# A change to a kernel

A Trainium2 kernel in raw Bass. Each change is traced through the code before it is run; then its result is given, and at the end why.

## The inputs

From the reference program:

~~~python
kernel_name = 'mk_vit_tower_postln_d2_tok_img1024_r4_4a0c2b'
~~~

The reference program's inputs, by name, type and shape:

~~~text
x: float32 [128, 3, 96, 96]
L0_tok_pixel_masks: float32 [4, 1, 168, 168]
L0_tok_conv_w: float32 [256, 3, 14, 14]
L0_tok_class_emb: float32 [256]
L0_tok_la_ln_q_g: float32 [256]
L0_tok_la_ln_q_b: float32 [256]
L0_tok_la_wq: float32 [256, 256]
L0_tok_la_ln_kv_g: float32 [256]
L0_tok_la_ln_kv_b: float32 [256]
L0_tok_la_wkv: float32 [256, 512]
L0_tok_la_proj_w: float32 [256, 256]
L0_tok_la_proj_b: float32 [256]
L0_tok_ga_ln_q_g: float32 [256]
L0_tok_ga_ln_q_b: float32 [256]
L0_tok_ga_wq: float32 [256, 256]
L0_tok_ga_ln_kv_g: float32 [256]
L0_tok_ga_ln_kv_b: float32 [256]
L0_tok_ga_wkv: float32 [256, 512]
L0_tok_ga_proj_w: float32 [256, 256]
L0_tok_ga_proj_b: float32 [256]
L0_tok_mod_w: float32 [256, 256]
L0_tok_mod_b: float32 [256]
L0_attn_Wq: float32 [256, 256]
L0_attn_bq: float32 [256]
L0_attn_Wk: float32 [256, 256]
L0_attn_bk: float32 [256]
L0_attn_Wv: float32 [256, 256]
L0_attn_bv: float32 [256]
L0_attn_Wo: float32 [256, 256]
L0_attn_bo: float32 [256]
L0_attn_gamma: float32 [256]
L0_attn_beta: float32 [256]
L0_ffn_router_W: float32 [256, 8]
L0_ffn_router_b: float32 [8]
L0_ffn_ln_g: float32 [8, 256]
L0_ffn_ln_b: float32 [8, 256]
L0_ffn_W1: float32 [8, 256, 1024]
L0_ffn_b1: float32 [8, 1024]
L0_ffn_W2: float32 [8, 1024, 256]
L0_ffn_b2: float32 [8, 256]
L1_attn_Wq: float32 [256, 512]
L1_attn_Wkv: float32 [256, 1024]
L1_attn_Wo: float32 [512, 256]
L1_ffn_Wg: float32 [256, 16]
L1_ffn_bg: float32 [16]
L1_ffn_W1: float32 [16, 256, 1024]
L1_ffn_b1: float32 [16, 1024]
L1_ffn_W2: float32 [16, 1024, 256]
L1_ffn_b2: float32 [16, 256]
~~~

## The kernel

This version passes the check below. Parts that the changes do not touch are left out, as marked.

~~~python
from contextlib import ExitStack
import concourse.bass as bass
from concourse import mybir
ALU = mybir.AluOpType
ACT = mybir.ActivationFunctionType
AX = mybir.AxisListType
F32 = mybir.dt.float32
I32 = mybir.dt.int32
U32 = mybir.dt.uint32
P = 128
STAGE = 99
def reuse(w, p, per):
# ... lines 13 to 15 left out
class Steps:
    def __init__(self, eng, sem):
        self.eng, self.sem, self.n = eng, sem, 0
# ... lines 19 to 22 left out
    def mark(self, ins):
        ins.then_inc(self.sem, 1)
        self.n = self.n + 1
        return self.n
    def after(self, n):
        self.eng.wait_ge(self.sem, n)
    def loop(self, base, trip, per):
        self.n = base + trip * per
def build_program(nc, x, conv_w, class_emb, tok_vecs, la_wq, la_wkv, la_proj_w, la_proj_b, ga_wq, ga_wkv,
# ... lines 32 to 35 left out
    C, _, PS, _ = conv_w.shape
    assert B == P and C == 2 * P
# ... lines 38 to 42 left out
    T = NW + 1
# ... lines 44 to 56 left out
    H1 = 8
    INNER = a1_wq.shape[1]
    D1 = INNER // H1
    KI = INNER // P
# ... lines 61 to 64 left out
    assert CAP < SLOT and F0 == f1_w1.shape[2]
# ... lines 66 to 70 left out
    with ctx:
        def sb(name, shape, dt=F32):
            return ctx.enter_context(nc.sbuf_tensor(name, shape, dt))
        def sem(name):
            return ctx.enter_context(nc.semaphore(name))
        IMG = CH * ROWS * IW
        AR = 45400
        arena = sb("arena", [P, AR])
        top = {}
        def at(off, size, pat=None, /, **kw):
            a = arena[:, off:off + size]
            return a.rearrange(pat, **kw) if pat else a
        img = at(0, IMG, "p (c i j) -> p c i j", c=CH, i=ROWS)
        o = IMG
        packed = at(o, 2 * KP, "p (s k) -> p s k", s=2); o += 2 * KP
        patchT = at(o, 2 * NCH * P, "p (s k n) -> p s k n", s=2, k=NCH); o += 2 * NCH * P
        pe_raw = at(o, NP * C, "p (n c) -> p n c", n=NP); o += NP * C
        xhat = at(o, NP * C, "p (n c) -> p n c", n=NP); o += NP * C
        kvw = at(o, NP * 2 * C, "p (n c) -> p n c", n=NP)
        convw_raw = at(o, KC * KP, "p (h k) -> p h k", h=KC)
        vec_raw = at(o + KC * KP, C)
        b1_raw = at(o + KC * KP + C, F0); o += NP * 2 * C
        kvnT = at(o, 2 * KC * P, "p (s k n) -> p s k n", s=2, k=KC); o += 2 * KC * P
        redT = at(o, KC * P, "p (k n) -> p k n", k=KC); o += KC * P
        q_sb = at(o, C); o += C
        agg = at(o, NW * C, "p (n c) -> p n c", n=NW); o += NW * C
        redb = at(o, NW * C, "p (n c) -> p n c", n=NW); o += NW * C
        red = at(o, C); o += C
        redhat = at(o, C); o += C
        convT = at(o, NCH * C, "p (k c) -> p k c", k=NCH); o += NCH * C
        def wt(n):
            nonlocal o
            a = at(o, KC * n, "p (k n) -> p k n", k=KC)
            o += KC * n
            return a
        wq_s, wkv_s, proj_s, gwq_s, gwkv_s, gproj_s, mod_s = wt(C), wt(2 * C), wt(C), wt(C), wt(2 * C), wt(C), wt(C)
        assert o <= AR, o
        o = 0
        a0w_s = at(0, KC * 3 * C, "p (k n) -> p k n", k=KC); o += KC * 3 * C
        a0wo_s = at(o, KC * C, "p (k n) -> p k n", k=KC); o += KC * C
        qkv0 = at(o, T * 3 * C, "p (t n) -> p t n", t=T); o += T * 3 * C
        prod0 = at(o, T * C, "p (s c) -> p s c", s=T); o += T * C
        weighted0 = [prod0, qkv0[:, :, 0:C], qkv0[:, :, C:2 * C]]
        local = at(o, NW * C, "p (n c) -> p n c", n=NW); o += NW * C
        lhat = at(o, NW * C, "p (n c) -> p n c", n=NW); o += NW * C
        gkv = at(o, NW * 2 * C, "p (n c) -> p n c", n=NW); o += NW * 2 * C
        gprod = at(o, NW * C, "p (n c) -> p n c", n=NW); o += NW * C
        gagg = at(o, C); o += C
        residual = at(o, T * C, "p (t c) -> p t c", t=T); o += T * C
        yln = at(o, T * C, "p (t c) -> p t c", t=T); o += T * C
        assert o <= 16384, o
        PAIR = 2 * KC * F0
        up_at = [0, 2 * PAIR, 4 * PAIR]
        down_at = [o_ + PAIR for o_ in up_at]
        aggT = at(16384, KC * NW * P, "p (k n) -> p k n", k=KC)
        w1_0 = [at(16384 + i * 2 * KC * F0, KC * F0, "p (k f) -> p k f", k=KC) for i in range(2)]
        w2_0 = [at(16384 + i * 2 * KC * F0 + KC * F0, FC * C, "p (f c) -> p f c", f=FC) for i in range(2)]
        o = 24576
        hB = at(o, T * C, "p (t c) -> p t c", t=T)
        squares = at(o, 2 * INNER); o += T * C
# ... lines 131 to 138 stand in the diff
        assert o - down_at[3] >= PAIR
        up_at.append(o)
        a1w_s = at(o, KC * 3 * INNER, "p (k n) -> p k n", k=KC); o += KC * 3 * INNER
        a1wo_s = at(o, KI * C, "p (k n) -> p k n", k=KI); o += KI * C
        assert o <= IMG + 2 * KP + 2 * NCH * P + 2 * NP * C + NP * 2 * C, o
        assert o - up_at[3] >= PAIR
        w1_1 = [at(i, PAIR, "p (e k f) -> p e k f", e=2, k=KC) for i in up_at]
        w2_1 = [at(i, PAIR, "p (e f c) -> p e f c", e=2, f=FC) for i in down_at]
# ... lines 147 to 152 stand in the diff
        SLOTS1 = 4
        xrow = at(o, SLOTS1 * C, "p (s c) -> p s c", s=SLOTS1); o += SLOTS1 * C
        xTs = at(o, SLOTS1 * KC * P, "p (s k n) -> p s k n", s=SLOTS1, k=KC); o += SLOTS1 * KC * P
        h_sb = at(o, F0); o += F0
        hb = at(o, F0); o += F0
        hTs = at(o, FC * P, "p (f n) -> p f n", f=FC); o += FC * P
        y_sb = at(o, SLOTS1 * C, "p (s c) -> p s c", s=SLOTS1); o += SLOTS1 * C
        b2_r = at(o, SLOTS1 * C, "p (s c) -> p s c", s=SLOTS1); o += SLOTS1 * C
        yg = at(o, 2 * T * C, "p (k t c) -> p k t c", k=2, t=T); o += 2 * T * C
        assert o <= AR, o
        rows_sb = sb("rows_sb", [P, 3 * C + 3 * C + 3 * C + C + E0 + E1])
        o = 0
        def row(n):
            nonlocal o
            o += n
            return rows_sb[:, o - n:o]
        projb_r, gprojb_r, modb_r, bqkv_r, bo_r, gamma_r, beta_r, cls_r, rb_r, bg_r = (
            row(C), row(C), row(C), row(3 * C), row(C), row(C), row(C), row(C), row(E0), row(E1))
        ident = sb("ident", [P, P])
        ones_sb = sb("ones_sb", [P, P])
        upper = sb("upper", [P, P])
        vecT = sb("vecT", [P, KC, 24])
        b1T = sb("b1T", [P, FC, 24])
        eps_sb = sb("eps_sb", [P, 1])
        gq_sb = sb("gq_sb", [P, C])
        stats = sb("stats", [P, NP, 6])
        mv = sb("mv", [P, NP, 2])
        sd = sb("sd", [P, NP])
        rs = sb("rs", [P, NP])
        sc = sb("sc", [P, NP, H8])
        ex = sb("ex", [P, NP, H8])
        hx = sb("hx", [P, 4, H8])
        zeros = sb("zeros", [P, C])
        S0 = sb("S0", [P, T, H0, T])
        S1 = sb("S1", [P, T, H1, T])
        hs = sb("hs", [P, 3, T * H0])
        ssq = sb("ssq", [P, T, 2 * H1])
        rnorm = sb("rnorm", [P, T, 2 * H1])
        neg16 = sb("neg16", [P, 1])
        rw_s = sb("rw_s", [P, KC, E0])
        wg_s = sb("wg_s", [P, KC, E1])
        iota_e = sb("iota_e", [P, E1])
        iota_t = sb("iota_t", [1, NT0 + 1])
        trash = sb("trash", [P, T])
        lg = sb("lg", [P, T, E1])
        lg2 = sb("lg2", [P, T, E1])
        best = sb("best", [P, T, 8])
        besti = sb("besti", [P, T, 8], U32)
        bestf = sb("bestf", [P, T, 2])
        oh = sb("oh", [P, 2, T, E1])
# ... lines 203 to 219 left out
        bank = [ctx.enter_context(nc.psum_tensor(f"bank{i}", [P, 512], F32)) for i in range(8)]
        b_top, b_tail, b_conv, b_kvT, b_kv, b_q = bank[0], bank[1], bank[2:4], bank[4], bank[5:7], bank[7]
        b_turn, b_mm = bank[0:2], bank[2:6]
        b_x, b_h, b_hT, b_y = bank[0], bank[1:3], bank[3:5], bank[5]
        convw_loaded = sem("convw_loaded")
        img_rows = [sem(f"img_rows{i}") for i in range(CS)]
        vecs_loaded = sem("vecs_loaded")
        cls_loaded = sem("cls_loaded")
        gwq_loaded = sem("gwq_loaded")
        tokw_loaded = sem("tokw_loaded")
        rows_loaded = sem("rows_loaded")
        consts_made = sem("consts_made")
        setup_turned = sem("setup_turned")
        setup_copied = sem("setup_copied")
        patch_packed = sem("patch_packed")
        patch_turned = sem("patch_turned")
        patchT_ready = sem("patchT_ready")
        conv_ready = sem("conv_ready")
        conv_copied = sem("conv_copied")
        var_ready = sem("var_ready")
        std_ready = sem("std_ready")
        xhat_ready = sem("xhat_ready")
        kvn_turned = sem("kvn_turned")
        kvnT_ready = sem("kvnT_ready")
        kv_ready = sem("kv_ready")
        kv_copied = sem("kv_copied")
        redhat_ready = sem("redhat_ready")
        red_turned = sem("red_turned")
        redT_ready = sem("redT_ready")
        q_ready = sem("q_ready")
        q_copied = sem("q_copied")
        scores_shifted = sem("scores_shifted")
        exps_ready = sem("exps_ready")
        agg_ready = sem("agg_ready")
        dve_step = sem("dve_step")
        act_step = sem("act_step")
        pool_step = sem("pool_step")
        turned = sem("turned")
        turned_copied = sem("turned_copied")
        product_ready = sem("product_ready")
        product_read = sem("product_read")
        rows_ready = sem("rows_ready")
        out_stored = sem("out_stored")
        a0w_loaded = sem("a0w_loaded")
        a1w_loaded = sem("a1w_loaded")
        gatew_loaded = sem("gatew_loaded")
        scratch_zeroed = sem("scratch_zeroed")
        logits_shifted = sem("logits_shifted")
        attn_exps = sem("attn_exps")
        squares_ready = sem("squares_ready")
# ... lines 270 to 275 stand in the diff
            def __init__(self, name, slots, scatters):
                self.slots = slots
                def s(what):
                    return sem(f"{name}_{what}")
                self.scattered = s("scattered")
                self.scatters = scatters
                self.x_loaded = [s(f"x_loaded{i}") for i in range(slots)]
                self.w1_loaded = [s(f"w1_loaded{i}") for i in range(slots)]
                self.w2_loaded = [s(f"w2_loaded{i}") for i in range(slots)]
                self.x_turned = s("x_turned")
                self.xT_ready = s("xT_ready")
                self.up_ready = s("up_ready")
                self.h_copied = s("h_copied")
                self.h_turned = s("h_turned")
                self.biased = s("biased")
                self.active = s("active")
                self.down_ready = s("down_ready")
                self.y_ready = s("y_ready")
                self.cur_ready = s("cur_ready")
                self.y_stored = [s(f"y_stored{i}") for i in range(slots)]
                self.y_free = s("y_free")
        ff0, ff1 = Ffn("ff0", 2, 2 * T), Ffn("ff1", SLOTS1, T)
        block = ctx.enter_context(nc.Block())
        def norm_n(which, t):
            first = NW * 4 + 3
            if which == 0:
                return first + (2 * t - 1 if t else 0)
            return first + (2 * t + 2 if t < T - 1 else 2 * T - 1)
        PRODUCTS_1 = 3 * NW + 1 + 2 * T + T + T + 1
        OUT_1 = PRODUCTS_1 + 4 * T
        TURNED_0 = 4 * NW + 2
        TURNED_1 = TURNED_0 + 3 * T
        N_VEC, N_TOKW, N_ROWS = 12, 6, 11
        N_CONST = 11
        R0 = 2 * NW + 1
        N_OUT = R0 + 2 + 6 * T
        def tiles(eng, lo, hi, slots, body):
            trips = (hi - 1 - lo) // slots
            if trips:
                with eng.Fori(0, trips) as i:
                    for s in range(slots):
                        body(i * slots + lo + s, s, i + lo // slots)
            for j in range(lo + trips * slots, hi):
                body(j, j % slots, j // slots)
        @block.sync
        def _(sp):
            sp.dma_start(convw_raw, conv_w.rearrange("(h p) c i j -> p h (c i j)", p=P)).then_inc(convw_loaded, 16)
            def image_rows(wr, pr):
                r = (wr * CS + pr) * PS
                if wr:
# ... lines 326 to 351 left out
            for dst in (xs0, xs1):
                n = dst.shape[0] // P
                sp.dma_start(dst.rearrange("(n p) c -> p n c", p=P), zeros[:, :].unsqueeze(1).to_broadcast([P, n, C]))\
# ... lines 355 to 360 left out
            sp.dma_start(a1w_s[:, :, 0:INNER], a1_wq.rearrange("(k p) n -> p k n", p=P)).then_inc(a1w_loaded, 16)
            sp.dma_start(a1w_s[:, :, INNER:3 * INNER], a1_wkv.rearrange("(k p) n -> p k n", p=P)).then_inc(a1w_loaded, 16)
# ... lines 363 to 405 left out
            if STAGE >= 3:
# ... lines 407 to 416 left out
            if STAGE >= 5:
# ... lines 418 to 428 left out
                for t in range(T):
                    sp.wait_ge(rows_ready, N_OUT - T + t + 1)
                    sp.dma_start(out[:, t, :], hA[:, t, :]).then_inc(out_stored, 16)
                sp.wait_ge(out_stored, 16 * T)
            if STAGE in (2, 3, 4):
                sp.wait_ge(rows_ready, [0, 0, R0 + 2 * T, R0 + 1 + 3 * T, R0 + 1 + 5 * T][STAGE])
                sp.dma_start(out, [0, 0, hB, hA, hB][STAGE]).then_inc(out_stored, 16)
                sp.wait_ge(out_stored, 16)
            if STAGE == 1:
                sp.wait_ge(rows_ready, 10)
# ... lines 439 to 441 left out
        def _(pool):
# ... lines 443 to 445 left out
                               pattern=[[-1, P]], channel_multiplier=1).then_inc(consts_made, 1)
            step(pool.memset(upper[:, :], 1.0))
            pool.affine_select(out=upper[:, :], in_=upper[:, :], compare_op=ALU.is_gt, fill=0.0, base=0,
                               pattern=[[1, P]], channel_multiplier=-1).then_inc(consts_made, 1)
            pool.memset(ones_sb[:, :], 1.0).then_inc(consts_made, 1)
            pool.memset(eps_sb[:, :], LN_EPS).then_inc(consts_made, 1)
            pool.memset(neg16[:, :], -16.0).then_inc(consts_made, 1)
            pool.memset(zeros[:, :], 0.0).then_inc(consts_made, 1)
            pool.memset(S0[:, :, :, :], -1e30).then_inc(consts_made, 1)
            pool.iota(iota_e[:, :], [[1, E1]], base=0, channel_multiplier=0,
                      allow_small_or_imprecise_dtypes=True).then_inc(consts_made, 1)
            pool.iota(iota_t[:, :], [[1, NT0 + 1]], base=0, channel_multiplier=0,
                      allow_small_or_imprecise_dtypes=True).then_inc(consts_made, 1)
            pool.iota(trash[:, :], [[P, T]], base=E1 * SLOT, channel_multiplier=1,
                      allow_small_or_imprecise_dtypes=True).then_inc(consts_made, 1)
            pool.iota(tile_starts[:, :], [[P, T]], base=0, channel_multiplier=0,
                      allow_small_or_imprecise_dtypes=True).then_inc(consts_made, 1)
            with pool.Fori(0, G) as wr:
                with pool.Fori(0, G) as wc:
                    w = wr * G + wc
                    for p in range(NP):
                        pr, pc = divmod(p, CS)
                        pool.wait_ge(img_rows[pr], wr * 16 + 16)
                        pool.wait_ge(patch_turned, reuse(w, p, NP))
                        src = img[:, :, bass.ds(wr * (CS * PS) + pr * PS, PS), bass.ds(wc * (CS * PS) + pc * PS, PS)]
                        pool.tensor_copy(packed[:, p % 2, :].rearrange("p (c i j) -> p c i j", c=CH, i=PS), src)\
                            .then_inc(patch_packed, 1)
            def store_tiles(ff, ys, count):
                n = ff.slots
                def store(j, s, i):
                    if not isinstance(j, int) or j:
                        pool.wait_ge(ff.y_stored[(s - 1) % n], i * 16 + (16 if s else 0))
                        pool.sem_inc(ff.y_free, 1)
                    pool.wait_ge(ff.y_ready, j + 1 + n)
                    pool.dma_start(ys[bass.ds(j * P, P), :], y_sb[:, s, :]).then_inc(ff.y_stored[s], 16)
                for j in range(n):
                    store(j, j, 0)
                tiles(pool, n, count, n, store)
                pool.wait_ge(ff.y_stored[(count - 1) % n], (count - 1) // n * 16 + 16)
            if STAGE >= 3:
                for ff in (ff0, ff1):
                    pool.sem_inc(ff.y_free, ff.slots)
                pool.wait_ge(slots_ready, 1)
                pool.wait_ge(scratch_zeroed, 32)
                for k in range(2):
                    for t in range(T):
                        pool.indirect_dma_start(xs0, bass.IndirectOffsetOnAxis(ap=slotu[:, k, t:t + 1], axis=0),
                                                hX[:, t, :], None).then_inc(ff0.scattered, 16)
                store_tiles(ff0, ys0, NT0)
                for t in range(T):
# ... lines 496 to 501 stand in the diff
                    pool.indirect_dma_start(xs1, bass.IndirectOffsetOnAxis(ap=slotu[:, 0, t:t + 1], axis=0),
                                            hB[:, t, :], None).then_inc(ff1.scattered, 16)
                store_tiles(ff1, ys1, NPAIR)
                for t in range(T):
                    pool.indirect_dma_start(yg[:, 0, t, :], None, ys1,
                                            bass.IndirectOffsetOnAxis(ap=gslotu[:, t:t + 1], axis=0)).then_inc(gathered[t], 16)
        @block.tensor
        def _(pe):
            pe.wait_ge(consts_made, N_CONST)
            pe.wait_ge(convw_loaded, 16)
            for k in range(NCH):
                kn = P if k < NCH - 1 else KT
                if k >= 2:
                    pe.wait_ge(setup_copied, k - 1)
                for h in range(KC):
                    ins = pe.transpose(bank[k % 2][0:kn, h * P:(h + 1) * P], convw_raw[:, h, k * P:k * P + kn], ident[:, :])
                ins.then_inc(setup_turned, 1)
            pe.wait_ge(setup_copied, NCH)
            for s in (patch_turned, conv_ready, kv_ready):
                pe.sem_inc(s, CREDIT)
            for ff in (ff0, ff1):
                for s in (ff.x_turned, ff.up_ready, ff.h_turned, ff.down_ready):
                    pe.sem_inc(s, ff.slots)
            def turn_patch(w, p):
                g = w * NP + p
                pe.wait_ge(patch_packed, g + 1)
                pe.wait_ge(patchT_ready, g + 1)
                for k in range(NCH - 1):
                    pe.transpose(b_top[:, k * P:(k + 1) * P], packed[:, p % 2, k * P:(k + 1) * P], ident[:, :])
                pe.transpose(b_tail[0:KT, 0:P], packed[:, p % 2, (NCH - 1) * P:KP], ident[:, :]).then_inc(patch_turned, 1)
            def project_patch(w, p):
                pe.wait_ge(patchT_ready, w * NP + p + 2)
                pe.wait_ge(conv_copied, reuse(w, p, NP))
                for k in range(NCH):
                    kn = P if k < NCH - 1 else KT
                    ins = pe.matmul(b_conv[p % 2][:, 0:C], patchT[0:kn, p % 2, k, :], convT[0:kn, k, :],
                                    start=(k == 0), stop=(k == NCH - 1))
                ins.then_inc(conv_ready, 1)
            def turn_normed(w, p):
                g = w * NP + p
                pe.wait_ge(xhat_ready, g + 2)
                pe.wait_ge(kvnT_ready, g + 1)
                for k in range(KC):
                    ins = pe.transpose(b_kvT[:, k * P:(k + 1) * P], xhat[:, p, k * P:(k + 1) * P], ident[:, :])
                ins.then_inc(kvn_turned, 1)
            def key_value(w, p):
                pe.wait_ge(kvnT_ready, w * NP + p + 2)
                pe.wait_ge(kv_copied, reuse(w, p, NP))
                for k in range(KC):
# ... lines 551 to 619 left out
            def project(xt, t, w_s, lo, hi, copied, chunks=KC, bias=None):
# ... lines 621 to 623 left out
                if n >= 4:
                    pe.wait_ge(product_read, n - 3)
# ... lines 626 to 648 left out
            for n in range(NW):
                pe.wait_ge(rows_ready, n + 1)
# ... lines 651 to 653 left out
            for n in range(NW):
                pe.wait_ge(rows_ready, NW + n + 1)
# ... lines 656 to 659 left out
            pe.wait_ge(product_read, 2 * NW)
# ... lines 661 to 666 left out
            pe.wait_ge(rows_ready, 2 * NW + 1)
# ... lines 668 to 672 left out
            pe.wait_ge(product_read, 3 * NW + 5)
# ... lines 674 to 677 left out
            assert n_turn[0] == TURNED_0
            for t in range(T):
                pe.wait_ge(rows_ready, R0 + t + 1)
# ... lines 681 to 685 left out
            if STAGE < 3:
                return
            def rank(rhs_own, rhs_all, width, totals=None):
                m = n_mm[0]
                n_mm[0] += 1
                pe.wait_ge(product_read, m - 3)
# ... lines 692 to 772 left out
            for t in range(T):
                pe.wait_ge(rows_ready, R0 + T + t + 1)
# ... lines 775 to 779 left out
            pe.wait_ge(rows_ready, R0 + 2 * T + 1)
            rank(msum[:, :, 0:E0], mcum[:, :, 0:E0], T * E0, (mcum[:, T - 1, 0:E0], msum[:, T - 1, 0:E0]))
            pe.wait_ge(product_read, n_mm[0])
# ... lines 783 to 785 left out
            if STAGE < 4:
                return
            pe.wait_ge(rows_ready, R0 + 1 + 2 * T + 1)
            turn_rows(hA[:, 0, :])
            pe.wait_ge(a1w_loaded, 48)
            for t in range(T):
                if t + 1 < T:
                    pe.wait_ge(rows_ready, R0 + 1 + 2 * T + t + 2)
                    turn_rows(hA[:, t + 1, :])
                for i in range(2):
                    project(XT, t, a1w_s, i * INNER, (i + 1) * INNER, n + t + 1)
            for t in range(T):
                project(XT, t, a1w_s, 2 * INNER, 3 * INNER, n + t + 1)
            n += T
            assert n_turn[0] == TURNED_1
            for t in range(T):
                pe.wait_ge(rows_ready, R0 + 1 + 3 * T + t + 1)
# ... lines 803 to 807 left out
            if STAGE < 5:
                return
            for t in range(T):
                pe.wait_ge(rows_ready, R0 + 1 + 4 * T + t + 1)
# ... lines 812 to 815 left out
            pe.wait_ge(rows_ready, R0 + 1 + 5 * T + 1)
            rank(msum[:, 0, :], None, E1)
            pe.wait_ge(product_read, n_mm[0])
# ... lines 819 to 821 left out
        def _(act):
# ... lines 823 to 828 left out
            for s in (conv_copied, kv_copied):
                act.sem_inc(s, CREDIT)
            for s in (patchT_ready, kvnT_ready):
                act.sem_inc(s, 1)
            for ff in (ff0, ff1):
                for s in (ff.xT_ready, ff.h_copied):
                    act.sem_inc(s, ff.slots)
                act.sem_inc(ff.active, ff.slots * 2)
# ... lines 837 to 946 left out
            for i in range(T + 2):
# ... lines 948 to 951 left out
                if STAGE >= 3:
# ... lines 953 to 960 left out
            if STAGE < 3:
# ... lines 962 to 1008 left out
            n_std, n_mm = 4 * NW + 2 + 2 * T + 2, [PRODUCTS_1]
            def product_copied(dst):
# ... lines 1011 to 1013 left out
                act.activation(dst, b_mm[n % 4][:, :], ACT.Copy).then_inc(product_read, 1)
            std(0, 1, n_std)
            std(1, 2, n_std + 1)
            if STAGE < 4:
# ... lines 1018 to 1021 left out
            def squared(t):
                for h in range(2 * H1):
                    own = slice(h * D1, (h + 1) * D1)
                    ins = act.activation(squares[:, own], qkv1[:, t, own], ACT.Square, accum_out=ssq[:, t, h:h + 1])
                return ins
            for t in range(T):
# ... lines 1028 to 1034 left out
                for i in range(2):
                    product_copied(qkv1[:, t, i * INNER:(i + 1) * INNER])
                act.wait_ge(product_read, n_mm[0])
                if t >= 2:
                    squared(t - 2)
            for t in range(T):
                product_copied(qkv1[:, t, 2 * INNER:3 * INNER])
# ... lines 1042 to 1046 left out
            act.activation(S1[:, :, :, :], S1[:, :, :, :], ACT.Exp, scale=16.0, bias=neg16[:, 0:1]).then_inc(attn_exps, 1)
# ... lines 1048 to 1050 left out
            if STAGE < 5:
# ... lines 1052 to 1061 left out
        def _(dve):
# ... lines 1063 to 1066 left out
            def normed(dst, src, i):
                return dve.tensor_scalar(dst, src, mv[:, i, 0:1], rs[:, i:i + 1], ALU.subtract, ALU.mult)
# ... lines 1069 to 1074 left out
            dve.sem_inc(xhat_ready, 1)
            dve.sem_inc(agg_ready, 1)
            for ff in (ff0, ff1):
                for s in (ff.cur_ready, ff.y_ready):
                    dve.sem_inc(s, ff.slots)
                dve.sem_inc(ff.biased, ff.slots * 2)
# ... lines 1081 to 1085 left out
            def weigh_values(w):
                dve.wait_ge(exps_ready, w + 1)
                step(dve.tensor_reduce(hx[:, 1, :], ex[:, :, :].rearrange("p n h -> p h n"), AX.X, ALU.add))
                step(dve.reciprocal(hx[:, 2, :], hx[:, 1, :]))
                step(dve.tensor_tensor(ex[:, :, :], ex[:, :, :], hx[:, 2, :].unsqueeze(1).to_broadcast([P, NP, H8]), ALU.mult))
                vals = kvw[:, :, C:2 * C]
                step(dve.tensor_tensor(vals.rearrange("p n (h d) -> p n h d", h=H8), vals.rearrange("p n (h d) -> p n h d", h=H8),
                                       ex[:, :, :].unsqueeze(3).to_broadcast([P, NP, H8, DH]), ALU.mult))
            def sum_values(w):
                vals = kvw[:, :, C:2 * C]
                dve.tensor_reduce(agg[:, bass.ds(w, 1), :].rearrange("p a c -> p (a c)"), vals.rearrange("p n c -> p c n"),
                                  AX.X, ALU.add).then_inc(agg_ready, 1)
            def window(w, first=False):
# ... lines 1099 to 1114 left out
                step(dve.tensor_reduce(redhat, pe_raw.rearrange("p n c -> p c n"), AX.X, ALU.add))
                finish(6, w)
                step(dve.tensor_scalar(red, redhat, 1.0 / NP, None, ALU.mult))
# ... lines 1118 to 1124 left out
                for lo, hi in ((0, 4), (4, NP - 1), (NP - 1, NP)):
                    dve.wait_ge(kv_copied, w * NP + hi + CREDIT)
                    keys = kvw[:, lo:hi, 0:C]
                    step(dve.tensor_tensor(keys, keys, q_sb.unsqueeze(1).to_broadcast([P, hi - lo, C]), ALU.mult))
                    step(dve.tensor_reduce(sc[:, lo:hi, :],
                                           keys.rearrange("p n (h d) -> p n h d", h=H8), AX.X, ALU.add))
                step(dve.tensor_reduce(hx[:, 0, :], sc[:, :, :].rearrange("p n h -> p h n"), AX.X, ALU.max))
                dve.tensor_tensor(sc[:, :, :], sc[:, :, :], hx[:, 0, :].unsqueeze(1).to_broadcast([P, NP, H8]),
# ... lines 1133 to 1148 left out
            for n in range(NW):
                b = product()
                dve.tensor_tensor(local[:, n, :], b[:, 0:C], redb[:, n, :], ALU.add).then_inc(product_read, 1)
                dve.wait_ge(product_read, n + 1)
                dve.bn_stats(stats[:, n, :], local[:, n, :]).then_inc(rows_ready, 1)
            dve.wait_ge(rows_ready, NW)
# ... lines 1155 to 1157 left out
            for n in range(NW):
                b = product()
                dve.tensor_tensor(hA[:, n, :], b[:, 0:C], modb_r, ALU.add).then_inc(product_read, 1)
            rstd(0, NW, NW * 4 + 2)
            for n in range(NW):
                normed(lhat[:, n, :], local[:, n, :], n).then_inc(rows_ready, 1)
            for n in range(NW):
                b = product()
                scored = step.mark(dve.tensor_tensor(gprod[:, n, :], b[:, 0:C], gq_sb[:, :], ALU.mult))
                dve.tensor_copy(gkv[:, n, C:2 * C], b[:, C:2 * C]).then_inc(product_read, 1)
                step.after(scored)
                ins = dve.tensor_reduce(sc[:, n, :], gprod[:, n, :].rearrange("p (h d) -> p h d", h=H8), AX.X, ALU.add)
            step(ins)
            dve.wait_ge(product_read, 3 * NW)
            step(dve.tensor_reduce(hx[:, 0, :], sc[:, 0:NW, :].rearrange("p n h -> p h n"), AX.X, ALU.max))
            dve.tensor_tensor(sc[:, 0:NW, :], sc[:, 0:NW, :], hx[:, 0, :].unsqueeze(1).to_broadcast([P, NW, H8]),
                              ALU.subtract).then_inc(scores_shifted, 1)
            dve.wait_ge(exps_ready, NW + 1)
            step(dve.tensor_reduce(hx[:, 1, :], ex[:, 0:NW, :].rearrange("p n h -> p h n"), AX.X, ALU.add))
            step(dve.reciprocal(hx[:, 2, :], hx[:, 1, :]))
            step(dve.tensor_tensor(ex[:, 0:NW, :], ex[:, 0:NW, :], hx[:, 2, :].unsqueeze(1).to_broadcast([P, NW, H8]), ALU.mult))
            step(dve.tensor_tensor(gprod.rearrange("p n (h d) -> p n h d", h=H8),
                                   gkv[:, :, C:2 * C].rearrange("p n (h d) -> p n h d", h=H8),
                                   ex[:, 0:NW, :].unsqueeze(3).to_broadcast([P, NW, H8, DH]), ALU.mult))
            dve.tensor_reduce(gagg, gprod.rearrange("p n c -> p c n"), AX.X, ALU.add).then_inc(rows_ready, 1)
            dve.wait_ge(rows_ready, 2 * NW + 1)
            step(dve.tensor_tensor(gprod[:, 0, :], cls_r, gprojb_r, ALU.add))
            def read_product(dst, row_):
                b = product()
                width = dst.free_size()
                if row_ is None:
                    dve.tensor_copy(dst, b[:, 0:width]).then_inc(product_read, 1)
                else:
                    dve.tensor_tensor(dst, b[:, 0:width], row_, ALU.add).then_inc(product_read, 1)
# ... lines 1192 to 1194 left out
            def spread(a, n, where):
                shape = list(a.shape)
                shape.insert(where, n)
                return a.unsqueeze(where).to_broadcast(shape)
            def scores0(t):
                dve.wait_ge(product_read, n_mm[0])
                pr = prod0[:, 0:t + 1, :]
                step(dve.tensor_tensor(pr, qkv0[:, 0:t + 1, C:2 * C], spread(qkv0[:, t, 0:C], t + 1, 1), ALU.mult))
                step(dve.tensor_reduce(S0[:, t, :, 0:t + 1].rearrange("p h s -> p s h"),
                                       pr.rearrange("p s (h d) -> p s h d", h=H0), AX.X, ALU.add))
# ... lines 1205 to 1207 left out
            dve.tensor_tensor(hA[:, NW, :], b[:, 0:C], gprod[:, 0, :], ALU.add).then_inc(product_read, 1)
# ... lines 1209 to 1213 left out
            step(dve.tensor_reduce(hs[:, 0, :], flat0, AX.X, ALU.max))
            dve.tensor_tensor(flat0, flat0, spread(hs[:, 0, :], T, 2), ALU.subtract).then_inc(logits_shifted, 1)
            dve.wait_ge(attn_exps, 1)
            step(dve.tensor_reduce(hs[:, 1, :], flat0, AX.X, ALU.add))
            step(dve.reciprocal(hs[:, 2, :], hs[:, 1, :]))
            step(dve.tensor_tensor(flat0, flat0, spread(hs[:, 2, :], T, 2), ALU.mult))
            for t in range(T):
# ... lines 1221 to 1223 left out
                ins = dve.tensor_tensor(pr[:, 0:t + 1, :].rearrange("p s (h d) -> p s h d", h=H0),
                                        qkv0[:, 0:t + 1, 2 * C:3 * C].rearrange("p s (h d) -> p s h d", h=H0),
                                        spread(S0[:, t, :, 0:t + 1].rearrange("p h s -> p s h"), D0, 3), ALU.mult)
# ... lines 1227 to 1229 left out
                ins.then_inc(rows_ready, 1)
            n_std = [NW * 4 + 2]
            dve.tensor_tensor(residual, hA, spread(beta_r, T, 1), ALU.add)
            banks = []
            for i in range(1, T + 3):
                ta, tb, tc = i - 1, i - 2, i - 3
                has_a, has_b, has_c = ta < T, 0 <= tb < T, 0 <= tc
                if has_c:
                    dve.wait_ge(std_ready, norm_n(1, tc))
                    inv_c = step.mark(dve.reciprocal(rs[:, tc:tc + 1], sd[:, tc:tc + 1]))
                if has_b:
                    dve.wait_ge(std_ready, norm_n(0, tb))
                    inv_b = step.mark(dve.reciprocal(rs[:, tb:tb + 1], sd[:, tb:tb + 1]))
                    centred = step.mark(dve.scalar_tensor_tensor(yln[:, tb, :], banks[tb][:, 0:C], mv[:, tb, 0:1], gamma_r,
                                                                 ALU.subtract, ALU.mult))
                if has_c:
                    step.after(inv_c)
                    normed(hB[:, tc, :], yln[:, tc, :], tc).then_inc(rows_ready, 1)
                if has_b:
                    step.after(centred)
                    summed = step.mark(dve.scalar_tensor_tensor(yln[:, tb, :], yln[:, tb, :], rs[:, tb:tb + 1],
                                                                residual[:, tb, :], ALU.mult, ALU.add))
                if has_a:
                    banks.append(product())
                    stats_a = step.mark(dve.bn_stats(stats[:, ta, :], banks[ta][:, 0:C]))
                if has_b:
                    step.after(summed)
                    stats_b = step.mark(dve.bn_stats(stats[:, tb, :], yln[:, tb, :]))
                if has_a:
                    step.after(stats_a)
                    dve.bn_aggr(mv[:, ta, :], stats[:, ta, :]).then_inc(var_ready, 1)
                if has_b:
                    step.after(stats_b)
                    dve.bn_aggr(mv[:, tb, :], stats[:, tb, :]).then_inc(var_ready, 1)
                    dve.sem_inc(product_read, 1)
            n_std[0] += 2 * T
            if STAGE < 3:
                return
            dve.wait_ge(rows_ready, R0 + 2 * T)
# ... lines 1269 to 1276 left out
            dve.wait_ge(product_read, n_mm[0])
# ... lines 1278 to 1285 left out
            step(dve.tensor_tensor(oh[:, :, :, 0:E0], spread(spread(iota_e[:, 0:E0], T, 1), 2, 1),
                                   spread(bestf[:, :, :].rearrange("p t k -> p k t"), E0, 3), ALU.is_equal))
# ... lines 1288 to 1294 left out
            dve.sem_inc(rows_ready, 1)
            n_std[0] += 1
            rstd(0, T, n_std[0])
            for t in range(T):
                ins = normed(hX[:, t, :], hB[:, t, :], t)
            step(ins)
            b = product()
            step(dve.tensor_tensor(full[:, :, :], spread(b[:, 256:256 + E0], T, 2), spread(tile_starts[:, :], E0, 1), ALU.is_gt))
            step(dve.tensor_reduce(ntile[:, :], full[:, :, :], AX.X, ALU.add))
            step(dve.tensor_tensor_scan(incl[:, :], ones_sb[:, 0:E0], ntile[:, :], 0.0, ALU.mult, ALU.add))
            step(dve.tensor_tensor(basee[:, :], incl[:, :], ntile[:, :], ALU.subtract))
            dve.scalar_tensor_tensor(rk[:, :, 0:E0], spread(basee[:, :], T, 1), float(P),
                                     b[:, 0:T * E0].rearrange("p (t e) -> p t e", t=T), ALU.mult, ALU.add).then_inc(product_read, 1)
            dve.wait_ge(product_read, n_mm[0])
            step(dve.tensor_tensor(oh[:, :, :, 0:E0], oh[:, :, :, 0:E0], spread(rk[:, :, 0:E0], 2, 1), ALU.mult))
            step(dve.tensor_reduce(slotf[:, :, :], oh[:, :, :, 0:E0], AX.X, ALU.add))
            dve.tensor_copy(slotu[:, :, :], slotf[:, :, :]).then_inc(slots_ready, 1)
            step(dve.tensor_tensor(cmp_t[:, :, :], spread(iota_t[:, 0:NT0], E0, 2), spread(incl[0:1, :], NT0, 1), ALU.is_ge))
            step(dve.tensor_reduce(eidf[:, :], cmp_t[:, :, :], AX.X, ALU.add))
# ... lines 1314 to 1323 left out
            step(dve.tensor_tensor(gate[:, 3, :], gate[:, 1, :], gate[:, 2, :], ALU.mult))
# ... lines 1325 to 1327 left out
            def biased0(ff, j, s):
                dve.wait_ge(ff.h_turned, j + 1 + ff.slots)
                dve.wait_ge(ff.active, (j + ff.slots) * 2)
                for n in range(2):
                    ins = dve.tensor_tensor(hb[:, n * 512:(n + 1) * 512].rearrange("p (f n) -> p f n", f=4),
                                            b_hT[n][:, :].rearrange("p (f n) -> p f n", f=4),
                                            spread(cur[:, s, 2 * KC + 4 * n:2 * KC + 4 * n + 4], P, 2), ALU.add)
                    ins.then_inc(ff.biased, 1)
            def biased1(ff, j, s):
                dve.wait_ge(ff.h_turned, j + 1 + ff.slots)
                dve.wait_ge(ff.active, (j + ff.slots) * 2)
                for n in range(2):
                    bias = b1T[:, 4 * n:4 * n + 4, bass.ds(j * 2 + E0, 2)]
                    ins = dve.tensor_tensor(hb[:, n * 512:(n + 1) * 512].rearrange("p (f e n) -> p f e n", f=4, e=2),
                                            b_hT[n][:, :].rearrange("p (f e n) -> p f e n", f=4, e=2),
                                            spread(bias, SLOT, 3), ALU.add)
# ... lines 1344 to 1362 left out
                    for s in range(n):
                        body(i * n + s, s, i)
                for j in range(n * trips, count):
                    body(j, j % n, j // n, count - j)
            with dve.register("tile_expert") as expert:
                def cur_read(j, s):
                    dve.reg_load(expert, eid[0:1, bass.ds(j, 1)])
                    e = dve.snap(expert, min_val=0, max_val=E0 - 1)
                    dve.wait_ge(ff0.xT_ready, j + 1)
                    dve.wait_ge(ff0.biased, j * 2 + 2)
                    dve.tensor_copy(cur[:, s, :].unsqueeze(1), tab[:, bass.ds(e, 1), :]).then_inc(ff0.cur_ready, 1)
                expert_tiles(ff0, NT0, cur_read, biased0, 2)
            for t in range(T):
                ins = dve.tensor_scalar(hX[:, t, :], hB[:, t, :], gate[:, 0, t:t + 1], None, ALU.mult)
            step(ins)
            def normed_tiles(first, second, dst):
                for t in range(T + 1):
                    more = t < T
                    if more:
                        made = step.mark(first(t))
                    if t:
                        n_std[0] += 1
                        dve.wait_ge(std_ready, n_std[0])
                        inv = step.mark(dve.reciprocal(rs[:, t - 1:t], sd[:, t - 1:t]))
                    if more and second is not None:
                        step.after(made)
                        made = step.mark(second(t))
                    if t:
                        step.after(inv)
                        normed(dst[:, t - 1, :], hX[:, t - 1, :], t - 1).then_inc(rows_ready, 1)
                    if more:
                        step.after(made)
                        step(dve.bn_stats(stats[:, t, :], hX[:, t, :]))
                        dve.bn_aggr(mv[:, t, :], stats[:, t, :]).then_inc(var_ready, 1)
            def add_expert(k):
                def add(t):
                    if k == 0:
                        dve.wait_ge(gathered[t], 16 * 2)
                    return dve.scalar_tensor_tensor(hX[:, t, :], yg[:, k, t, :], gate[:, 2 + k, t:t + 1], hX[:, t, :],
                                                    ALU.mult, ALU.add)
                return add
            normed_tiles(add_expert(0), add_expert(1), hA)
            if STAGE < 4:
                return
            copied = n_mm[0]
            n_mm[0] += 3 * T
            def scores(dst, n, a, b_):
                step(dve.tensor_tensor(prod1[:, 0:n, :], a, b_, ALU.mult))
                step(dve.tensor_reduce(dst, prod1[:, 0:n, :].rearrange("p s (h d) -> p s h d", h=H1), AX.X, ALU.add))
            for t in range(T):
# ... lines 1413 to 1420 stand in the diff
            step(dve.tensor_tensor(S1[:, :, :, :], S1[:, :, :, :], spread(rnorm[:, :, 0:H1], T, 3), ALU.mult))
            dve.tensor_tensor(S1[:, :, :, :], S1[:, :, :, :], spread(rnorm[:, :, H1:].rearrange("p s h -> p h s"), T, 1),
                              ALU.mult).then_inc(logits_shifted, 1)
            dve.wait_ge(attn_exps, 3)
            flat1 = S1[:, :, :, :].rearrange("p t h s -> p (t h) s")
            hs1 = hs[:, :, 0:T * H1]
            step(dve.tensor_reduce(hs1[:, 0, :], flat1, AX.X, ALU.add))
            step(dve.tensor_scalar(hs1[:, 1, :], hs1[:, 0, :], 1e-6, None, ALU.max))
            step(dve.reciprocal(hs1[:, 2, :], hs1[:, 1, :]))
            step(dve.tensor_tensor(flat1, flat1, spread(hs1[:, 2, :], T, 2), ALU.mult))
            dve.wait_ge(product_read, n_mm[0])
            def attended(t):
                b = product()
                dve.tensor_tensor(hX[:, t, :], b[:, 0:C], hA[:, t, :], ALU.add).then_inc(product_read, 1)
                dve.wait_ge(product_read, n_mm[0])
                return dve.bn_stats(stats[:, t, :], hX[:, t, :])
            for t in range(T):
                pr = weighted1[t % 3]
                if t >= 3:
                    dve.wait_ge(turned, TURNED_1 + t - 2)
                step(dve.tensor_tensor(pr.rearrange("p s (h d) -> p s h d", h=H1),
                                       qkv1[:, :, 2 * INNER:].rearrange("p s (h d) -> p s h d", h=H1),
                                       spread(S1[:, t, :, :].rearrange("p h s -> p s h"), D1, 3), ALU.mult))
                dve.tensor_tensor(pr[:, 0:2, :], pr[:, 0:2, :], pr[:, 2:4, :], ALU.add).then_inc(rows_ready, 1)
                if t >= 2:
                    attended(t - 2)
            attended(T - 2)
            step(attended(T - 1))
            for t in range(T):
                ins = dve.bn_aggr(mv[:, t, :], stats[:, t, :])
            ins.then_inc(var_ready, 1)
            n_std[0] += 1
            rstd(0, T, n_std[0])
            for t in range(T):
                normed(hB[:, t, :], hX[:, t, :], t).then_inc(rows_ready, 1)
            if STAGE < 5:
                return
            for t in range(T):
                read_product(lg[:, t, :], bg_r)
            dve.wait_ge(product_read, n_mm[0])
            step(dve.tensor_reduce(gate[:, 0, :], lg[:, :, :], AX.X, ALU.max))
            dve.tensor_tensor(lg[:, :, :], lg[:, :, :], spread(gate[:, 0, :], E1, 2), ALU.subtract).then_inc(logits_shifted, 1)
            dve.wait_ge(attn_exps, 4)
            for t in range(T):
                ins = dve.max(best[:, t, :], lg2[:, t, :])
            step(ins)
            for t in range(T):
                ins = dve.max_index(besti[:, t, :], best[:, t, :], lg2[:, t, :])
            step(ins)
            step(dve.tensor_copy(bestf[:, :, :], besti[:, :, 0:2]))
            step(dve.tensor_tensor(oh[:, 0, :, :], spread(iota_e[:, :], T, 1), spread(bestf[:, :, 0], E1, 2), ALU.is_equal))
            dve.tensor_reduce(msum[:, 0, :], oh[:, 0, :, :].rearrange("p t e -> p e t"), AX.X, ALU.add).then_inc(rows_ready, 1)
            tiles_before(E1)
            step(dve.tensor_reduce(gate[:, 1, :], lg2[:, :, :], AX.X, ALU.add))
            step(dve.reciprocal(gate[:, 2, :], gate[:, 1, :]))
            b = product()
            dve.tensor_tensor(rk[:, :, :], mcum[:, :, :], spread(b[:, 0:E1], T, 1), ALU.add).then_inc(product_read, 1)
            dve.wait_ge(product_read, n_mm[0])
            step(dve.tensor_tensor(oh[:, 0, :, :], oh[:, 0, :, :], rk[:, :, :], ALU.mult))
            step(dve.tensor_reduce(slotf[:, 0, :], oh[:, 0, :, :], AX.X, ALU.add))
            step(dve.tensor_scalar(gate[:, 0, :], slotf[:, 0, :], float(CAP), None, ALU.is_lt))
            step(dve.tensor_scalar(slotf[:, 1, :], slotf[:, 0, :], float(CAP), None, ALU.min))
            step(dve.scalar_tensor_tensor(slotf[:, 1, :], bestf[:, :, 0], float(SLOT), slotf[:, 1, :], ALU.mult, ALU.add))
            step(dve.tensor_copy(gslotu[:, :], slotf[:, 1, :]))
            step(dve.tensor_tensor(slotf[:, 1, :], slotf[:, 1, :], trash[:, :], ALU.subtract))
            step(dve.tensor_tensor(slotf[:, 1, :], slotf[:, 1, :], gate[:, 0, :], ALU.mult))
            step(dve.tensor_tensor(slotf[:, 1, :], slotf[:, 1, :], trash[:, :], ALU.add))
            dve.tensor_copy(slotu[:, 0, :], slotf[:, 1, :]).then_inc(slots_ready, 1)
            step(dve.tensor_tensor(gate[:, 3, :], gate[:, 0, :], gate[:, 2, :], ALU.mult))
            expert_tiles(ff1, NPAIR, lambda j, s: None, biased1, 3)
            def expert_row(t):
                dve.wait_ge(gathered[t], 16 * 3)
                return dve.scalar_tensor_tensor(hX[:, t, :], yg[:, 0, t, :], gate[:, 3, t:t + 1], hB[:, t, :],
                                                ALU.mult, ALU.add)
# ... lines 1495 to 1509 left out
    B, T, C = inputs["x"].shape[0], 5, inputs[A0 + "Wo"].shape[1]
# ... lines 1511 to 1523 left out
~~~

## The check

Each version is built for the chip and then run in the instruction-level simulator with its race detector on. The run must end, and the outputs must be finite and agree with the reference within bounds. A version can fail by a data race, a semaphore race, a deadlock, NaN or inf, wrong values, a read of memory that it has not written, or a refusal by the build. The simulator fills memory that was never written with NaN and refuses most reads of bytes that still belong to an earlier tile.

## Change 1, to the kernel above

~~~diff
--- before.py
+++ after.py
@@ -131,8 +131,10 @@
         assert 2 * INNER <= T * C
         down_at.append(o)
         hA = at(o, T * C, "p (t c) -> p t c", t=T); o += T * C
-        hX = at(o, T * C, "p (t c) -> p t c", t=T); o += T * C
+        hX = at(o, T * C, "p (t c) -> p t c", t=T)
+        pool_at = [o]; o += T * C
         XT = at(o, KC * T * P, "p (k n) -> p k n", k=KC); o += KC * T * P
+        pool_at.append(o)
         XT2 = at(o, KC * T * P, "p (k n) -> p k n", k=KC); o += KC * T * P
         OT = at(o - 2 * KC * T * P, KI * T * P, "p (k n) -> p k n", k=KI)
         assert KI == 2 * KC
@@ -147,6 +149,8 @@
         work = o
         qkv1 = at(o, T * 3 * INNER, "p (t n) -> p t n", t=T); o += T * 3 * INNER
         prod1 = at(o, T * INNER, "p (s c) -> p s c", s=T); o += T * INNER
+        pool_prod = [at(i, 2 * INNER, "p (s c) -> p s c", s=2) for i in pool_at]
+        assert 2 * INNER <= T * C
         weighted1 = [prod1, qkv1[:, :, 0:INNER], qkv1[:, :, INNER:2 * INNER]]
         assert o <= AR, o
         o = work
@@ -270,6 +274,8 @@
         norms_ready = sem("norms_ready")
         table_ready = sem("table_ready")
         slots_ready = sem("slots_ready")
+        pool_products = sem("pool_products")
+        pool_products_used = sem("pool_products_used")
         route_ready = sem("route_ready")
         gathered = [sem(f"gathered{t}") for t in range(T)]
         class Ffn:
@@ -496,6 +502,16 @@
                     for k in range(2):
                         pool.indirect_dma_start(yg[:, k, t, :], None, ys0,
                                                 bass.IndirectOffsetOnAxis(ap=slotu[:, k, t:t + 1], axis=0)).then_inc(gathered[t], 16)
+            if STAGE >= 4:
+                pool.wait_ge(rows_ready, R0 + 1 + 3 * T)
+                for t in range(1, T):
+                    pool.wait_ge(product_read, PRODUCTS_1 + 2 * t + 2)
+                    if t >= 3:
+                        pool.wait_ge(pool_products_used, t - 2)
+                    n = min(t, 2)
+                    pool.tensor_tensor(pool_prod[t % 2][:, 0:n, :], qkv1[:, 0:n, 0:INNER],
+                                       qkv1[:, t, INNER:2 * INNER].unsqueeze(1).to_broadcast([P, n, INNER]),
+                                       ALU.mult).then_inc(pool_products, 1)
             if STAGE >= 5:
                 pool.wait_ge(slots_ready, 2)
                 for t in range(T):
@@ -1413,8 +1429,14 @@
                 dve.wait_ge(product_read, copied + 2 * t + 2)
                 scores(S1[:, t, :, 0:t + 1].rearrange("p h s -> p s h"), t + 1,
                        qkv1[:, 0:t + 1, INNER:2 * INNER], spread(qkv1[:, t, 0:INNER], t + 1, 1))
+                if t > 2:
+                    scores(S1[:, 2:t, :, t], t - 2, qkv1[:, 2:t, 0:INNER], spread(qkv1[:, t, INNER:2 * INNER], t - 2, 1))
                 if t:
-                    scores(S1[:, 0:t, :, t], t, qkv1[:, 0:t, 0:INNER], spread(qkv1[:, t, INNER:2 * INNER], t, 1))
+                    n = min(t, 2)
+                    dve.wait_ge(pool_products, t)
+                    dve.tensor_reduce(S1[:, 0:n, :, t], pool_prod[t % 2][:, 0:n, :].rearrange("p s (h d) -> p s h d", h=H1),
+                                      AX.X, ALU.add).then_inc(pool_products_used, 1)
+            dve.wait_ge(pool_products_used, T - 1)
             dve.wait_ge(norms_ready, 1)
             step(dve.tensor_scalar(ssq[:, :, :], rnorm[:, :, :], 1e-12, None, ALU.max))
             step(dve.reciprocal(rnorm[:, :, :], ssq[:, :, :]))
~~~

### Trace

1. The diff, hunk by hunk.
 - Hunk 1 records two arena offsets in `pool_at`: the start of `hX` and the start of `XT2`.
 - Hunk 2 makes `pool_prod`, two views of 2*INNER floats at those offsets.
 - Hunk 3 adds semaphores `pool_products` and `pool_products_used`.
 - Hunk 4 gives GpSimd four `tensor_tensor` multiplies, t = 1..4, reading `qkv1` and writing `pool_prod[t % 2]`.
 - Hunk 5 narrows the DVE's second `scores` call to rows 2..t-1, reduces the GpSimd products into `S1[:, 0:n, :, t]`, and adds a final wait.

2. Sizes. C = 256, KC = 2, T = 5. `KI == 2 * KC` gives INNER = 512, so D1 = 64. Offsets are `hB` 24576, `hA` 25856, `hX` 27136, `XT` 28416, `XT2` 29696 and end 30976. `pool_prod[0]` covers 27136..28160, inside `hX` (1280 wide). `pool_prod[1]` covers 29696..30720, inside `XT2` (KC*T*P = 1280). Neither touches `XT` or `hA`, which are live during the projections. `squares` covers 24576..25600, inside `hB`. No arena growth occurs, and `down_at`, `up_at` and `OT` keep their offsets.

3. Does the pair of halves still cover every score? The first `scores` fills s = 0..t of row t. For column t over earlier rows:
 - t=1: n=1, row 0 from GpSimd.
 - t=2: n=2, rows 0,1.
 - t=3: rows 0,1 from GpSimd, row 2 from the DVE with count 1.
 - t=4: rows 0,1 from GpSimd, rows 2,3 from the DVE with count 2.

 The operands match the removed call: queries `0:INNER` of earlier rows and key `INNER:2 * INNER` of row t. All 25 pairs are written once.

4. Are the `qkv1` rows present when GpSimd reads them? It waits `product_read` at PRODUCTS_1 + 2t + 2. PRODUCTS_1 = 12+1+10+5+5+1 = 34, and ACT starts its stage 4 count from `[PRODUCTS_1]`. ACT issues two copies per row, each with `then_inc(product_read, 1)`. Value 38 follows rows 0 and 1 (t=1); value 44 follows rows 0..4 (t=4). ACT is strict FIFO, so the count stands for finished copies in order. The DVE waits on the same form, `copied + 2 * t + 2`. The DVE's own count also reaches 34: 3*NW+1, 2T, T, T and one rank product.

 Can another engine's increment fill this count? The DVE's last earlier increment is the `rk` product, followed by `dve.wait_ge(product_read, n_mm[0])`. Stage 4 projections start only from `hA` rows made after it, and the DVE adds none until `attended`. Only ACT's increments satisfy these waits.

5. Is `hX` free when t=2 writes `pool_prod[0]`? Stage 3 reads `hX` in `normed(dst[:, t - 1, :], hX[:, t - 1, :], t - 1).then_inc(rows_ready, 1)`. Counts on `rows_ready` are R0 = 9, then T weighted rows, T rows of `hB`, 1 for the rank, and T rows of `hA`: R0 + 1 + 3T = 25. This agrees with `N_OUT = R0 + 2 + 6 * T`. GpSimd waits exactly 25, the last normed row. The `bn_stats` reads were stepped earlier. The scatter DMAs out of `hX` feed `ff0.scattered`, whose waits are in left-out lines, but the DVE rewrites `hX` after the ff0 tiles, before this point.

6. Is `XT2` free at t=1? Its printed relative is `OT`, and its other users are in left-out lines. The printed stage 4 projections read `XT` only. The earlier `project` matmuls had all produced products counted by PRODUCTS_1, and GpSimd waits for at least 38, so any router matmul that read `XT2` has finished. The `OT` copies by ACT follow `pe.wait_ge(rows_ready, R0 + 1 + 3 * T + t + 1)`. Those counts start with the DVE's weighting, after it has waited `pool_products` for t=4 and `pool_products_used` for T-1. The chain GpSimd, DVE, PE, ACT orders that overwrite.

7. Slot reuse. Writes go t=1 to slot 1, t=2 to 0, t=3 to 1, t=4 to 0. At t=3 the wait is `pool_products_used` >= 1, the finished reduce of t=1; at t=4 it is >= 2, the reduce of t=2. Only the DVE increments that semaphore, in order. The DVE at t waits `pool_products` >= t. Since each Pool instruction's completion covers all eight cores, value t means that product has landed. The two Pool writes to one slot are ordered through the DVE as well.

8. Is a cycle possible? DVE t=1 needs Pool 1, which needs rows 25 and product 38. Neither depends on the new reduces. Pool 3 needs DVE 1; Pool 4 needs DVE 2; DVE 4 needs Pool 4. PE and ACT run on `product_read` without these semaphores. Pool reaches `pool.wait_ge(slots_ready, 2)` after the four multiplies, and that comes from stage 5. Pool's preceding gathers were already issued, so `gathered[t]` can be met. No loop closes.

9. DVE neighbours. The new reduce is not stepped. The next `scores` writes `prod1` and other cells of `S1`, so nothing reads its result early. `dve.wait_ge(pool_products_used, T - 1)` = 4 precedes the scaling of `S1`, closing the read-after-write that the Trainium skill's VectorE page says DRAIN does not make safe. `prod1` is handled by stepped calls. Later overwrites of `qkv1` through `weighted1[1]` and `[2]`, and of `hX` in `attended`, follow `pool_products` = 4.

10. Could a weight load land on the buffers? `w2_1[3]` covers 25856..29952: `hA`, `hX`, `XT` and the start of `XT2`. Its wait is in left-out lines, but it must already follow `attended`, which reads `hA` and writes `hX` after the scores. The `w2_1[3]` load therefore falls later than the products.

11. Legality. All three operands are fp32 in SBUF with 128 partitions; the key is broadcast by a zero step on a free dim. No PSUM is touched by GpSimd. The reduce is 4-D [P, n, 8, 64] over X to [P, n, 8], like the old one. `n` is local in both functions, and PRODUCTS_1 is bound before the block. Two more semaphores stay below the 256 on the core, of which some are reserved, by the printed names.

12. Weighing. No printed line leaves an unordered access. The riskiest new access is the t=1 write over `XT2`, whose older users are unseen; the `product_read` wait above PRODUCTS_1 closes it. The next is the `hX` write, closed by `pool.wait_ge(rows_ready, R0 + 1 + 3 * T)`. The forecast is a pass.

Verdict before the run: it passes the check (chance of passing: 90 in 100).

### Result

The version passed the check.

## Why change 1 passed

A near version failed with a data race:

~~~text
RaceCondition: Single-core race (core 0)
WRITE(arena) without proper synchronization with prior op READ(arena) which is DVE instruction #494, but this WRITE is only synchronized with DVE instructions through #493.
Prior Instruction I-4298 : DVE TensorReduce wait:S[pool_products]>=1 out=[dt.float32@S1_set+1:[[200, 128], [5, 8]]] in=[dt.float32@arena_set+29696:[[45400, 128], [64, 8], [1, 64]]] op=AluOpType.add axis=AxisListType.X  update:S[dve_step]++1
[cut]
~~~

From that version to this one:

~~~diff
--- before.py
+++ after.py
@@ -1435,8 +1435,7 @@
                     n = min(t, 2)
                     dve.wait_ge(pool_products, t)
-                    step.mark(dve.tensor_reduce(S1[:, 0:n, :, t], pool_prod[t % 2][:, 0:n, :].rearrange("p s (h d) -> p s h d", h=H1),
-                                                AX.X, ALU.add))
-                    dve.sem_inc(pool_products_used, 1)
-            step.after(step.n)
+                    dve.tensor_reduce(S1[:, 0:n, :, t], pool_prod[t % 2][:, 0:n, :].rearrange("p s (h d) -> p s h d", h=H1),
+                                      AX.X, ALU.add).then_inc(pool_products_used, 1)
+            dve.wait_ge(pool_products_used, T - 1)
             dve.wait_ge(norms_ready, 1)
             step(dve.tensor_scalar(ssq[:, :, :], rnorm[:, :, :], 1e-12, None, ALU.max))
~~~

The easiest place to break is the reuse of the two `pool_prod` slots. GpSimd writes slot 1 at t=1 and t=3, and slot 0 at t=2 and t=4. Before t=3 and t=4 it waits `pool.wait_ge(pool_products_used, t - 2)`, so value 1 must mean that the DVE has finished reading slot 1. It does, because the increment rides on the read itself: `AX.X, ALU.add).then_inc(pool_products_used, 1)`.

The near version put `step.mark` on the reduce and then issued `dve.sem_inc(pool_products_used, 1)`. The message names the t=1 reduce: it reads arena offset 29696, waits `pool_products` >= 1, and updates only `dve_step`. The later write is counted as synchronized only through #493, one instruction short of that reduce, #494. The message does not print the write; it is likely the t=3 multiply into the same slot.

The rule comes from the Trainium skill's PSUM page. An increment on an engine instruction fires at completion, while a sequencer-only one waits only for earlier instructions to be dispatched.

The attached increment also serves `dve.wait_ge(pool_products_used, T - 1)`: value 4 means that all four reduces have written `S1`. The near version covered that part with `step.after(step.n)`.

On a chip. No chip run of this version is shown, and a pass in the simulator leaves that open.

The trace in hindsight. Step 7 decided it: it paired each reused slot with the finished reduce of two trips earlier. It took "the finished reduce" from the attached `then_inc` without quoting it or contrasting it with a separate increment, and that is the point on which the near version failed. The offset 29696 in step 2 is also the one in the message; 34, 38, 44, the `rows_ready` count of 25 and the 25 score pairs all recount. Step 6, on older users of `XT2`, step 5, on the scatter reads of `hX`, and step 10, on the late weight load, rest partly on left-out lines. The pass settles these doubts for the simulator's race check only.

To carry over. When work moves to another engine through reused buffers, check that the increment that frees a slot is attached to the instruction that reads it or to a later compute instruction of the same engine, or, if it is issued as a separate semaphore instruction, that a wait covering that read or an explicit drain stands between them.
